# A change to a kernel

A Trainium2 kernel in raw Bass. Each change is traced through the code before it is run; then its result is given, and at the end why.

## The inputs

From the reference program:

~~~python
kernel_name = 'mk_flamingo_gated_d2_seqx_r4_6bc519'
~~~

The reference program's inputs, by name, type and shape:

~~~text
x: float32 [8, 512, 256]
ctx_1024: float32 [8, 512, 256]
fside_BxSx4_0: float32 [8, 512, 4]
g_xattn: float32 [2]
g_ffn: float32 [2]
L0_xattn_Wq: float32 [1024, 256]
L0_xattn_bq: float32 [1024]
L0_xattn_Wk: float32 [1024, 256]
L0_xattn_bk: float32 [1024]
L0_xattn_Wv: float32 [1024, 256]
L0_xattn_bv: float32 [1024]
L0_xattn_Wo: float32 [256, 1024]
L0_xattn_bo: float32 [256]
L0_xattn_Wg: float32 [16, 16]
L0_xattn_bg: float32 [16]
L0_ffn_in_proj_w: float32 [768, 256]
L0_ffn_in_proj_b: float32 [768]
L0_ffn_out_proj_w: float32 [256, 256]
L0_ffn_out_proj_b: float32 [256]
L0_ffn_ln1_g: float32 [256]
L0_ffn_ln1_b: float32 [256]
L0_ffn_ln2_g: float32 [256]
L0_ffn_ln2_b: float32 [256]
L0_ffn_wg: float32 [256, 8]
L0_ffn_w1: float32 [8, 256, 1024]
L0_ffn_b1: float32 [8, 1024]
L0_ffn_w2: float32 [8, 1024, 256]
L0_ffn_b2: float32 [8, 256]
L1_xattn_WQ: float32 [256, 256]
L1_xattn_bQ: float32 [256]
L1_xattn_WK: float32 [256, 256]
L1_xattn_bK: float32 [256]
L1_xattn_WV: float32 [256, 256]
L1_xattn_bV: float32 [256]
L1_xattn_Wl: float32 [256, 2048]
L1_xattn_bl: float32 [256]
L1_ffn_W_fc: float32 [1024, 256]
L1_ffn_W_proj: float32 [256, 1024]
~~~

## The kernel

This version passes the check below. Parts that the changes do not touch are left out, as marked.

~~~python
import math
from contextlib import ExitStack, contextmanager
import numpy as np
import concourse.bass as bass
from concourse import mybir
F32 = mybir.dt.float32
F16 = mybir.dt.float16
ALU = mybir.AluOpType
ACT = mybir.ActivationFunctionType
AXIS_X = mybir.AxisListType.X
P = 128
B, S, D = 8, 512, 256
C = D // P
T = B * S
H0, DK = 16, 64
PAIRS = H0 // 2
HG = H0 // 4
QB = S // P
NT = S // 32
KT = S // P
HM, DM = 4, 64
E, FF = 8, 1024
CAP = T // E
WAVE = 1000.0
TURN = 6.283185
ROUND = 12582912.0
WSCALE = 64.0
CLIP = 1e-6
EPS = 1e-5
MASKED = -1e30
SEP = 9
class Mark:
    def __init__(self, sem, value, order=0):
        self.sem, self.value, self.order = sem, value, order
def latest(marks):
    by_sem = {}
    for m in marks:
        if m is not None and (m.sem not in by_sem or by_sem[m.sem].order < m.order):
            by_sem[m.sem] = m
    return by_sem.values()
class Counter:
    def __init__(self, nc, name, table, prime=0):
        self.name, self.sem, self.table = name, nc.alloc_semaphore(name), table
        self.base, self.k, self.frames = prime, 0, []
        self.total = 0
    def enter(self, loop, i):
        per = self.table["per"].get((loop, self.name), 1)
        self.frames.append((loop, self.base, self.k, per, self.total))
        self.base, self.k = (self.base + self.k) + i * per if per else self.base + self.k, 0
    def leave(self, rounds):
        loop, base, k, _, _ = self.frames.pop()
        per = self.table["new_per"][(loop, self.name)] = self.k
        self.base, self.k = base, k + rounds * per
    def mark(self, ins, name=None, step=1):
        ins.then_inc(self.sem, step)
        self.k += step
        self.total += step
        if name is not None:
            self.table["new_names"][(self.name, name)] = self.k
        return Mark(self.sem, self.base + self.k, self.total)
    def now(self):
        return Mark(self.sem, self.base + self.k, self.total)
    def before(self, name):
        per, entered = self.frames[-1][3:]
        k = self.table["names"].get((self.name, name), 1) - per
        return Mark(self.sem, self.base + k, entered + k)
class Engine:
    def __init__(self, nc, name, eng, table, prime):
        self.e = eng
        self.count = Counter(nc, name, table, prime)
        if prime:
            eng.sem_inc(self.count.sem, prime)
    def wait(self, *marks):
        for m in latest(marks):
            self.e.wait_ge(m.sem, m.value)
    def __call__(self, ins_of, *marks, name=None):
        self.wait(*marks)
        return self.count.mark(ins_of(self.e), name)
def build(nc, table, io):
    o = io.__getitem__
    PRIME = 1200
# ... lines 82 to 85 left out
    dmas = {}
    def dma_counter(name):
        if name not in dmas:
            dmas[name] = Counter(nc, "dma_" + name, table)
            assert not loops, name
        return dmas[name]
    loops = []
    @contextmanager
    def loop(name, n):
        with nc.Fori(0, n) as i:
            loops.append(name)
            every = [pe.count, act.count, dve.count, pool.count, *dmas.values()]
            for c in every:
                c.enter(name, i)
            yield i
            for c in every:
                c.leave(n)
            loops.pop()
    def load(name, dst, src, *marks, eng=None):
        q = eng or nc.sync
        for m in latest(marks):
            q.wait_ge(m.sem, m.value)
        return dma_counter(name).mark(q.dma_start(dst, src), step=16)
    for name in ("const", "wx", "x", "xres", "ctx", "x1out", "z", "w1", "w2", "b1", "wb", "x1in0", "x1in1", "ctx10", "ctx11",
                 "out0", "out1"):
        dma_counter(name)
    def barrier():
        nc.all_engine_barrier()
    def sb(ctx, name, shape, dt=F32):
        return ctx.enter_context(nc.sbuf_tensor(name, shape, dt))
    x1_dram = nc.dram_tensor("x1_scratch", (B, C, P, S), F32, kind="Internal").ap()
    with ExitStack() as top:
        bank = [top.enter_context(nc.psum_tensor(f"bank{i}", [P, 512], F32)) for i in range(8)]
        ident = sb(top, "ident", [P, P])
# ... lines 120 to 124 left out
        def col(name, c=0):
            k = COLS.index((name, c))
            return cols[:, k:k + 1]
# ... lines 128 to 135 left out
        def matmul(out, pairs, *marks, name=None):
            pe.wait(*marks)
            for n, (lhsT, rhs) in enumerate(pairs):
                last = nc.tensor.matmul(out, lhsT, rhs, start=(n == 0), stop=(n == len(pairs) - 1))
            return pe.count.mark(last, name)
        def interleave(*streams):
            left = list(streams)
            while left:
                for pair in list(left):
                    for _ in range(pair[1]):
                        if next(pair[0], left) is left:
                            left.remove(pair)
                            break
        def layernorm(src, dst, sq, std, mean_ps, var_ps, ready, free, scale=None, shift=None,
                      shaped=lambda a: a):
            out = []
            for _ in layernorm_steps(src, dst, sq, std, mean_ps, var_ps, ready, free, scale, shift, shaped, out):
                pass
            return out
        def layernorm_steps(src, dst, sq, std, mean_ps, var_ps, ready, free, scale=None, shift=None,
                            shaped=lambda a: a, out=None):
            m_mean = matmul(mean_ps, [(ones_mean[:, :], src(c)) for c in range(C)], *ready, *free)
            yield
            m_sq = []
            for c in range(C):
                m_c = dve(lambda e: e.tensor_tensor(shaped(dst(c)), src(c), shaped(mean_ps), ALU.subtract), m_mean)
                m_sq.append(act(lambda e: e.activation(sq[:, c, :], dst(c), ACT.Square), m_c))
            yield
            m_var = matmul(var_ps, [(ones_mean[:, :], sq[:, c, :]) for c in range(C)], m_sq[-1])
            m_std = act(lambda e: e.activation(std[:, :], var_ps, ACT.Sqrt, bias=eps_col[:, 0:1]), m_var)
            yield
            m_r = dve(lambda e: e.reciprocal(std[:, :], std[:, :]), m_std)
            for c in range(C):
                m = dve(lambda e: e.tensor_tensor(dst(c), dst(c), std[:, :], ALU.mult), m_r)
                if scale is not None:
                    m = dve(lambda e: e.tensor_scalar(dst(c), dst(c), scale(c), shift(c), ALU.mult, ALU.add), m)
                out.append(m)
            yield
        with ExitStack() as ctx:
# ... lines 175 to 190 left out
            xres = sb(ctx, "xres", [P, C, S])
# ... lines 192 to 243 left out
            def load_next(b):
                load("x", xin[:, :, :], o("xT")[bass.ds(b, 1)].rearrange("o c p s -> p (o c) s"))
                load("x", box[:, :], o("boxT")[bass.ds(b, 1)].rearrange("o k s -> (o k) s"))
                load("ctx", cin[:, :, :], o("ctxT")[bass.ds(b, 1)].rearrange("o c p s -> p (o c) s"))
            def keys(banks):
                for i in range(PAIRS):
                    k = banks[i % 2]
                    m = matmul(bank[k][:, :], [(wk[:, c, i * P:(i + 1) * P], cin[:, c, :]) for c in range(C)],
                               dmas["ctx"].now(), bank_free[k])
                    bank_free[k] = act(lambda e: e.activation(kT[:, i, :], bank[k][:, :], ACT.Identity,
                                                              bias=col("bk", i)), m)
                    yield
            def values_by_key(banks):
                for i in range(2 * KT):
                    kt, n, k = i // 2, i % 2, banks[i % 2]
                    m = matmul(bank[k][:, :], [(cin[:, c, kt * P:(kt + 1) * P], wv[:, c, n * 512:(n + 1) * 512])
                                               for c in range(C)], dmas["ctx"].now(), bank_free[k])
                    bank_free[k] = act(lambda e: e.activation(vv[:, kt, n * 512:(n + 1) * 512], bank[k][:, :],
                                                              ACT.Copy), m)
                    yield
            def queries(banks, heads_read):
                m_xn = []
                yield from layernorm_steps(lambda c: xin[:, c, :], lambda c: xn[:, c, :], lnsq, std,
                                           bank[banks[0]][:, :], bank[banks[1]][:, :], [dmas["x"].now()],
                                           [bank_free[k] for k in banks], out=m_xn)
                for i in range(PAIRS):
                    k = banks[i % 2]
                    m = matmul(bank[k][:, :], [(wq[:, c, i * P:(i + 1) * P], xn[:, c, :]) for c in range(C)],
                               *m_xn, bank_free[k])
                    bank_free[k] = dve(lambda e: e.tensor_scalar(qT[:, i, :], bank[k][:, :], col("bq", i),
                                                                 DK ** -0.5, ALU.add, ALU.mult), m, *heads_read)
                    yield
# ... lines 276 to 287 left out
                def clip(j0):
                    for j in range(j0, j0 + 4):
                        m = act(lambda e: e.activation(feat32[:, j, 0, :], rb, ACT.Abs, bias=cen_b[:, 0, j:j + 1]))
                        m = dve(lambda e: e.tensor_scalar(feat32[:, j, 0, :], feat32[:, j, 0, :],
                                                          cen_b[:, 1, j:j + 1], 1e-3, ALU.mult, ALU.max), m)
                    return m
                def wrap(j0, m):
                    quad = slice(j0, j0 + 4)
                    m = dve(lambda e: e.tensor_scalar(feat32[:, quad, 0, :], feat32[:, quad, 0, :],
                                                      col("pix_freq"), None, ALU.mult), m)
                    m = dve(lambda e: e.tensor_scalar(feat32[:, quad, 1, :], feat32[:, quad, 0, :],
                                                      ROUND, -ROUND, ALU.add, ALU.add), m)
                    return dve(lambda e: e.tensor_tensor(feat32[:, quad, 0, :], feat32[:, quad, 0, :],
                                                         feat32[:, quad, 1, :], ALU.subtract), m)
# ... lines 302 to 376 left out
            def block_diagonals(g, q, *marks):
                s = g % 2
                act.wait(*marks)
                for h in range(2):
                    rows = slice(64 * h, 64 * h + 64)
                    src = qT[rows, 2 * g:2 * g + 2, bass.ds(q * P, P)].rearrange("p a (j i) -> p a j i", i=32)
                    act(lambda e: e.activation(qbd[rows, s, :, :, 32 * h:32 * h + 32], src, ACT.Copy))
                for h in range(4):
                    rows = slice(32 * h, 32 * h + 32)
                    src = sepA[rows, g, bass.ds(q * P, P)].rearrange("p (j i) -> p j i", i=32)
                    m = act(lambda e: e.activation(abd[rows, s, :, 32 * h:32 * h + 32], src, ACT.Copy))
                return m
            def transition(done, b):
                read = []
                last = project_out(done, read) if done is not None else iter(())
                next(last, None)
                interleave((features(b, [4, 5]), 2), (keys([2, 3]), 1), (last, 1), (values_by_key([4, 5]), 1),
                           (queries([6, 7], read), 1))
                block_diagonals(0, 0, dve.count.now())
                if done is not None:
                    m = dmas["x1out"].now()
                    nc.sync.wait_ge(m.sem, m.value)
                barrier()
            def attention_tiles():
                with loop("qblock", QB) as q:
                    NTILE = HG * QB
# ... lines 403 to 407 left out
                    def finish_tile(t):
                        s = t % 2
                        free = m_TR[t - 2] if t >= 2 else pe.count.before(f"tr{t + 14}")
                        m_stt[t] = dve(lambda e: e.scalar_tensor_tensor(
                            pb[:, s, :], Gb[s][:, :], CLIP * WSCALE, eb[:, s, :], ALU.max, ALU.mult,
                            accum_out=small[:, s, 0:1]), m_G[t], m_exp[t], free, name=f"stt{t}")
                        m = dve(lambda e: e.reciprocal(small[:, s, 1:2], small[:, s, 0:1]), m_stt[t])
                        m_P[t] = dve(lambda e: e.tensor_scalar(pb[:, s, :], pb[:, s, :], small[:, s, 1:2], None,
                                                               ALU.mult), m, name=f"P{t}")
                    def transpose_tile(t):
                        s, g, j = t % 2, t // QB, t % QB
                        free = m_ev[t - 2] if t >= 2 else act.count.before(f"ev{t + 14}")
                        pe.wait(m_P[t], free)
                        for kt in range(KT):
                            last = nc.tensor.transpose(Tb[s][:, kt * P:(kt + 1) * P],
# ... lines 423 to 425 left out
                        m_ev[t] = act(lambda e: e.activation(
                            ptT[:, g % 2, :, :, 32 * j:32 * j + 32],
                            Tb[s][:, :].rearrange("p (k h i) -> p k h i", k=KT, h=4), ACT.Copy),
                            m_TR[t], free, name=f"ev{t}")
                    def values(g):
                        out = Ob[g % 2]
                        pe.wait(m_ev[QB * g + QB - 1], m_ov.get(g - 2) or dve.count.before(f"ov{g + 2}"))
                        for a in range(2):
                            for kt in range(KT):
                                for h in range(2):
                                    hh = 2 * a + h
                                    last = nc.tensor.matmul(
                                        out[64 * h:64 * h + 64, a * P:(a + 1) * P],
                                        vv[:, kt, (4 * g + hh) * DK:(4 * g + hh + 1) * DK],
                                        ptT[:, g % 2, kt, hh, :], start=(kt == 0), stop=(kt == KT - 1))
                        m_pv[g] = pe.count.mark(last, f"pv{g}")
                        for a in range(2):
                            m_ov[g] = dve(lambda e: e.tensor_scalar(
                                qT[:, 2 * g + a, bass.ds(q * P, P)], out[:, a * P:(a + 1) * P],
                                col("bv", 2 * g + a), None, ALU.add), m_pv[g], name=f"ov{g}" if a else None)
                    for t in range(NTILE):
                        s, g, j = t % 2, t // QB, t % QB
                        if j == 0:
                            pe.wait(m_bd[g])
                        pe.wait(m_exp[t - 2] if t >= 2 else act.count.before(f"exp{t + 14}"))
                        for a in range(2):
                            last = nc.tensor.matmul(Sb[s][64 * a:64 * a + 64, :], qbd[:, g % 2, a, j, :],
                                                    kT[:, 2 * g + a, :], start=True, stop=True)
                        m_S[t] = pe.count.mark(last, f"S{t}")
                        grp = q * QB + j
                        pe.wait(m_stt[t - 2] if t >= 2 else dve.count.before(f"stt{t + 14}"))
                        nc.tensor.matmul(Gb[s][:, :], abd[:, g % 2, j, :], sepB[:, :], start=True, stop=False)
                        for f in range(2):
# ... lines 459 to 491 left out
            def attention():
                attention_tiles()
                barrier()
            def tiles_of(b, more):
                load("xres", xres[:, :, :], o("xT")[bass.ds(b, 1)].rearrange("o c p s -> p (o c) s"))
                if more:
                    load_next(b + 1)
                attention()
# ... lines 500 to 505 left out
            for _ in project_out(B - 1, []):
                pass
            nc.sync.wait_ge(dmas["x1out"].now().sem, dmas["x1out"].now().value)
            barrier()
        with ExitStack() as outer:
            y1T = sb(outer, "y1T", [P, C, T])
# ... lines 512 to 514 left out
            b12 = sb(outer, "b12", [E, D])
            with ExitStack() as ctx:
                w_in = sb(ctx, "w_in", [P, C, 3 * D])
                w_out = sb(ctx, "w_out", [P, C, D])
                mask = sb(ctx, "mask", [P, P])
                zin = sb(ctx, "zin", [P, C, B, 64])
                z = sb(ctx, "z", [P, C, 512])
                sq = sb(ctx, "sq", [P, C, 512])
                std = sb(ctx, "stdb", [P, 512])
                qk = sb(ctx, "qk", [P, 4, 4, P])
                vt = sb(ctx, "vt", [P, 4, D])
                sm = sb(ctx, "sm", [P, 2, HM, P])
                pt = sb(ctx, "pt", [P, 2, HM, P])
                stat = sb(ctx, "stat", [P, 2, 3, HM])
                oT = sb(ctx, "oT", [P, C, 512])
                yb = sb(ctx, "yb", [P, C, 512])
                w1e = sb(ctx, "w1e", [P, FF // P, D])
                w2e = sb(ctx, "w2e", [P, FF // P, D])
                b1e = sb(ctx, "b1e", [P, FF // P, E])
                load("wb", w_in[:, :, :], o("in_wT").rearrange("(c p) n -> p c n", p=P))
                load("wb", w_out[:, :, :], o("out_wT").rearrange("(c p) n -> p c n", p=P))
                load("wb", mask[:, :], o("mask"))
                load("wb", b12[:, :], o("b2"))
                barrier()
                with loop("experts", E) as x:
                    barrier()
                    a = load("w1", w1e[:, :, :], o("w1T")[bass.ds(x, 1)].rearrange("o (k p) d -> p (o k) d", p=P))
                    c_ = load("w2", w2e[:, :, :], o("w2")[bass.ds(x, 1)].rearrange("o (k p) d -> p (o k) d", p=P))
                    d_ = load("b1", b1e[:, :, :], o("b1x")[bass.ds(x, 1)].rearrange("o p k e -> p (o k) e"))
                    for c in range(C):
                        m = matmul(bank[c][:, 0:D], [(w1e[:, k, c * P:(c + 1) * P], w2e[:, k, :])
                                                     for k in range(FF // P)], a, c_)
                        act(lambda e: e.activation(w12[:, bass.ds(x, 1), c, :].rearrange("p o d -> p (o d)"),
                                                   bank[c][:, 0:D], ACT.Copy), m)
                    m = matmul(bank[2][0:E, 0:D], [(b1e[:, k, :], w2e[:, k, :]) for k in range(FF // P)], d_)
                    dve(lambda e: e.tensor_tensor(b12[:, :], b12[:, :], bank[2][0:E, 0:D], ALU.add), m,
                        dmas["wb"].now())
                barrier()
                with loop("mha", S // 64) as sblk:
                    barrier()
                    for c in range(C):
                        z_in = load("z", zin[:, c, :, :],
                                    x1_dram[:, c, :, bass.ds(sblk * 64, 64)].rearrange("b p s -> p b s"))
                    m_z = layernorm(lambda c: zin[:, c, :, :].rearrange("p b (t s) -> p t b s", t=4),
                                    lambda c: z[:, c, :], sq, std, bank[0][:, :], bank[1][:, :], [z_in], [],
                                    shaped=lambda a: a.rearrange("p (t b s) -> p t b s", t=4, b=B))
                    free = {}
                    for i in range(4):
                        k = 2 + i % 2
                        m = matmul(bank[k][:, :], [(w_in[:, c, i * P:(i + 1) * P], z[:, c, :]) for c in range(C)],
                                   *m_z, free.get(k))
                        free[k] = dve(lambda e: e.tensor_scalar(
                            qk[:, i, :, :].rearrange("p t n -> p (t n)"), bank[k][:, :], col("b_in", i),
                            DM ** -0.5 if i < 2 else 1.0, ALU.add, ALU.mult), m)
                    for t in range(4):
                        k = 4 + t % 2
                        m = matmul(bank[k][:, 0:D], [(z[:, c, t * P:(t + 1) * P], w_in[:, c, 2 * D:3 * D]) for c in range(C)],
                                   free.get(k))
                        free[k] = act(lambda e: e.activation(vt[:, t, :], bank[k][:, 0:D], ACT.Copy), m)
                    m_q = dve.count.now()
                    m_exp, m_pt, m_tr, m_pv, m_ov, m_sub = {}, {}, {}, {}, {}, {}
                    for t in range(4):
                        s = t % 2
                        pe.wait(m_q, m_sub.get(t - 2), free.get(2 + s), free.get(4 + s))
                        for h in range(HM):
                            rows = slice(64 * (h % 2), 64 * (h % 2) + 64)
                            last = nc.tensor.matmul(bank[s + 4 * (h % 2)][:, (h // 2) * P:(h // 2 + 1) * P],
                                                    qk[rows, h // 2, t, :], qk[rows, 2 + h // 2, t, :],
                                                    start=True, stop=True)
                        m = pe.count.mark(last)
                        for h in range(2):
                            m_sub[t] = dve(lambda e: e.tensor_tensor(
                                sm[:, s, h:HM:2, :],
                                bank[s + 4 * h][:, 0:2 * P].rearrange("p (h k) -> p h k", h=2),
                                mask[:, :].unsqueeze(1).to_broadcast([P, 2, P]), ALU.add), m,
                                m_tr.get(t - 2))
                        m = dve(lambda e: e.tensor_reduce(stat[:, s, 0, :], sm[:, s, :, :], AXIS_X, ALU.max),
# ... lines 592 to 595 left out
                            m_e = act(lambda e: e.activation(sm[:, s, h, :], sm[:, s, h, :], ACT.Exp,
                                                             bias=stat[:, s, 0, h:h + 1],
                                                             accum_out=stat[:, s, 1, h:h + 1]), m)
                        m = dve(lambda e: e.reciprocal(stat[:, s, 2, :], stat[:, s, 1, :]), m_e)
                        for h in range(HM):
                            m_p = dve(lambda e: e.tensor_scalar(sm[:, s, h, :], sm[:, s, h, :],
                                                                stat[:, s, 2, h:h + 1], None, ALU.mult), m)
                        pe.wait(m_p, m_pt.get(t - 2))
                        for h in range(HM):
                            last = nc.tensor.transpose(bank[2 + s][:, h * P:(h + 1) * P], sm[:, s, h, :],
                                                       ident[:, :])
                        m_tr[t] = pe.count.mark(last)
                        m_pt[t] = act(lambda e: e.activation(
                            pt[:, s, :, :], bank[2 + s][:, :].rearrange("p (h k) -> p h k", h=HM), ACT.Copy),
                            m_tr[t], m_pv.get(t - 2))
                        pe.wait(m_pt[t], m_ov.get(t - 2))
                        for h in range(HM):
                            last = nc.tensor.matmul(
                                bank[6 + s][64 * (h % 2):64 * (h % 2) + 64, (h // 2) * P:(h // 2 + 1) * P],
                                vt[:, t, h * DM:(h + 1) * DM], pt[:, s, h, :], start=True, stop=True)
                        m_pv[t] = pe.count.mark(last)
                        for c in range(C):
                            m_ov[t] = dve(lambda e: e.tensor_scalar(
                                oT[:, c, t * P:(t + 1) * P], bank[6 + s][:, c * P:(c + 1) * P],
                                col("b_in", 4 + c), None, ALU.add), m_pv[t])
                    for c in range(C):
                        m = matmul(bank[4 + c][:, :], [(w_out[:, i, c * P:(c + 1) * P], oT[:, i, :])
                                                       for i in range(C)], m_ov[3])
                        m_r = dve(lambda e: e.scalar_tensor_tensor(z[:, c, :], bank[4 + c][:, :], col("b_out", c),
                                                                   z[:, c, :], ALU.add, ALU.add), m)
                    layernorm(lambda c: z[:, c, :], lambda c: yb[:, c, :], sq, std, bank[0][:, :],
                              bank[1][:, :], [m_r], [], lambda c: col("ln1_g", c), lambda c: col("ln1_b", c))
                    for c in range(C):
                        y_v = y1T[:, c, :].rearrange("p (b s) -> p b s", b=B)[:, :, bass.ds(sblk * 64, 64)]
                        dve(lambda e: e.tensor_copy(y_v.rearrange("p b (t s) -> p t b s", t=4),
                                                    yb[:, c, :].rearrange("p (t b s) -> p t b s", t=4, b=B)),
                            dve.count.now())
                barrier()
            with ExitStack() as ctx:
                wg = sb(ctx, "wg", [P, C, E])
                tri = sb(ctx, "tri", [P, P])
                ones = sb(ctx, "ones", [P, P])
                rank = sb(ctx, "rank", [P, E])
                ys = sb(ctx, "ys", [P, C, S])
                NTT = T // P
# ... lines 641 to 647 left out
                dve(lambda e: e.memset(ones[:, :], 1.0))
                nc.sync.wait_ge(m_w.sem, m_w.value)
                barrier()
                with loop("logits", B) as b:
                    for c in range(C):
                        m = dve(lambda e: e.tensor_copy(ys[:, c, :], y1T[:, c, bass.ds(b * S, S)]),
                                pe.count.before("lg"), name="ys")
                    pe.wait(m, dve.count.before("lgc"))
                    for t in range(KT):
                        for c in range(C):
# ... lines 658 to 664 left out
                def chain(ins_of):
                    return dve(ins_of, dve.count.now())
# ... lines 667 to 676 left out
                m = act(lambda e: e.activation(wrk[:, :, :], wrk[:, :, :], ACT.Exp), m_hot)
                dve.wait(m)
                chain(lambda e: e.tensor_reduce(top1[:, :, 0], wrk[:, :, :], AXIS_X, ALU.add))
                chain(lambda e: e.reciprocal(top1[:, :, 0], top1[:, :, 0]))
                flat = "p t e -> p (t e)"
                m_in = matmul(bank[0][:, 0:NTT * E], [(tri[:, :], hot[:, :, :].rearrange(flat))], m_hot)
                m_tot = matmul(bank[1][:, 0:NTT * E], [(ones[:, :], hot[:, :, :].rearrange(flat))])
                dve.wait(m_tot)
                chain(lambda e: e.memset(pre[0][:, 0:1, :], 0.0))
                chain(lambda e: e.tensor_copy(pre[0][:, 1:NTT, :].rearrange(flat), bank[1][:, 0:(NTT - 1) * E]))
# ... lines 687 to 700 left out
            with ExitStack() as ctx:
# ... lines 702 to 709 left out
                def flat(a):
                    return a[:, :, :].rearrange("p c s -> p (c s)")
                class Stream:
                    def __init__(self, n):
                        self.n, self.bank = n, bank[4 * n:4 * n + 4]
                        for name, shape in (("xb", [P, C, S]), ("cb", [P, C, S]), ("cs", [P, KT, E]),
                                            ("cT", [E, S]), ("wide", [P, 4, S]), ("yn", [P, C, S]),
                                            ("sq", [P, C, S]), ("std", [P, S]), ("q1", [P, C, S]),
                                            ("k1", [P, C, S]), ("v1", [P, KT, D]), ("st1", [P, 2, 4]),
                                            ("pT1", [P, KT, S]), ("x3", [P, C, S]), ("y", [P, C, S]),
                                            ("mem", [P, C, S])):
                            self.__dict__[name] = sb(ctx, f"{name}_{n}", shape)
                        self.spikes_done = None
# ... lines 723 to 728 left out
                for i, part in enumerate(wl_in):
                    v = part[:, :, :].rearrange("p h (c n) -> p h c n", c=C)
                    m_w = load("wb", v, wl_dram[:, 4 * i:4 * i + 4])
                    wl8 += [v[:, h] for h in range(4)]
                nc.sync.wait_ge(m_w.sem, m_w.value)
                barrier()
                dve(lambda e: e.tensor_tensor(wls[:, :, :], wl8[0], wl8[1], ALU.add))
# ... lines 736 to 738 left out
                barrier()
                def layer1(st, b):
                    xb, cb, cs, cT, yn, sq, std, q1, k1, v1, st1, pT1 = (
                        st.xb, st.cb, st.cs, st.cT, st.yn, st.sq, st.std, st.q1, st.k1, st.v1, st.st1, st.pT1)
# ... lines 743 to 746 left out
                    m = dve(lambda e: e.tensor_copy(cs[:, :, :], coef[:, bass.ds(b * KT, KT), :]))
                    pe.wait(m)
                    for t in range(KT):
                        last = nc.tensor.transpose(bk[0][0:E, t * P:(t + 1) * P], cs[:, t, :], ident[:, :])
# ... lines 751 to 754 left out
                    ye = [st.wide[:, 0:2, :], st.wide[:, 2:4, :]]
                    pe.wait(m_cT)
                    for c in range(C):
                        nc.tensor.matmul(acc[c][:, :], b12[:, c * P:(c + 1) * P], cT[:, :], start=True, stop=False)
                    m_w, m_a = {}, {}
                    yv = [y1T[:, c, bass.ds(b * S, S)] for c in range(C)]
                    def weigh(x):
                        k = x % 2
                        m = matmul(bk[k][:, :], [(ident[0:E, x:x + 1].to_broadcast([E, P]), cT[:, :])], m_w.get(x - 2), m_cT)
                        for c in range(C):
                            m_w[x] = dve(lambda e: e.tensor_tensor(ye[k][:, c, :], yv[c], bk[k][:, :], ALU.mult),
                                         m, m_a.get(x - 2))
                    weigh(0)
                    for x in range(E):
                        if x + 1 < E:
                            weigh(x + 1)
                        pe.wait(m_w[x])
                        for c in range(C):
                            for i in range(C):
# ... lines 774 to 797 left out
                    for _ in layernorm_steps(lambda c: r[:, c, :], lambda c: yn[:, c, :], sq, std, bk[0][:, :],
# ... lines 799 to 801 left out
                        yield
                    dve.wait(x_in)
                    for c in range(C):
                        m = dve(lambda e: e.scalar_tensor_tensor(xb[:, c, :], yn[:, c, :], TF0, xb[:, c, :],
# ... lines 806 to 822 left out
                    def softmax(t):
                        s = t % 2
                        m_S[t] = matmul(bk[s][:, :], [(q1[:, c, t * P:(t + 1) * P], k1[:, c, :])
                                                      for c in range(C)], m_q, m_v, m_e.get(t - 2))
                        m = dve(lambda e: e.tensor_reduce(st1[:, s, 0:1], bk[s][:, :], AXIS_X, ALU.max), m_S[t],
                                m_e.get(t - 2))
                        m = dve(lambda e: e.tensor_scalar(st1[:, s, 1:2], st1[:, s, 0:1], -1.0, None, ALU.mult), m)
                        m_e[t] = act(lambda e: e.activation(p1[:, s, :], bk[s][:, :], ACT.Exp,
                                                            bias=st1[:, s, 1:2], accum_out=st1[:, s, 2:3]),
                                     m, m_tr.get(t - 2))
                    def normalise(t):
                        s = t % 2
                        m = dve(lambda e: e.reciprocal(st1[:, s, 3:4], st1[:, s, 2:3]), m_e[t])
                        m_p[t] = dve(lambda e: e.tensor_scalar(p1[:, s, :], p1[:, s, :], st1[:, s, 3:4], None,
                                                               ALU.mult), m)
                    def turn(t):
                        s = t % 2
                        pe.wait(m_p[t], free[2 + s])
                        for kt in range(KT):
                            last = nc.tensor.transpose(bk[2 + s][:, kt * P:(kt + 1) * P],
                                                       p1[:, s, kt * P:(kt + 1) * P], ident[:, :])
                        m_tr[t] = pe.count.mark(last)
                        m_ev[t] = free[2 + s] = act(lambda e: e.activation(
                            pT1[:, :, t * P:(t + 1) * P],
                            bk[2 + s][:, :].rearrange("p (k i) -> p k i", k=KT), ACT.Copy), m_tr[t])
# ... lines 848 to 877 left out
                    def project(i):
                        pe.wait(m_h[i], free[2], free[3])
                        for c in range(C):
                            last = nc.tensor.matmul(bk[2 + c][:, :], wpr[:, i, c * P:(c + 1) * P], hb[:, i % 4, :],
                                                    start=(i == 0), stop=(i == FF // P - 1))
                        m_pr[i] = pe.count.mark(last)
# ... lines 884 to 895 left out
                    for c in range(C):
                        dve(lambda e: e.tensor_copy(st.y[:, c, :], bk[2 + c][:, :]), m_pr[FF // P - 1])
                def spikes(st, b):
                    y, mem = flat(st.y), flat(st.mem)
                    now = dve.count.now
# ... lines 901 to 915 left out
                def both_spikes(done):
                    for st in streams:
                        yield from spikes(st, 2 * done + st.n)
                def pair(n, done):
                    a, b = (layer1(st, 2 * n + st.n) for st in streams)
                    sp = both_spikes(done) if done is not None else iter(())
                    for _ in range(LAG):
                        next(a)
                        next(sp, None)
                    interleave((a, 1), (b, 1), (sp, 1))
                    for st in streams:
                        if done is not None:
                            nc.sync.wait_ge(st.spikes_done.sem, st.spikes_done.value)
                        st.spikes_done = None
                    barrier()
# ... lines 931 to 935 left out
                for st in streams:
                    nc.sync.wait_ge(st.spikes_done.sem, st.spikes_done.value)
                barrier()
LAG = 8
COLS = [(n, c) for n, k in (("bq", 8), ("bk", 8), ("bv", 8), ("bo", 2), ("b_in", 6), ("b_out", 2),
                            ("ln1_g", 2), ("ln1_b", 2), ("ln2_g", 2), ("ln2_b", 2), ("L1bq", 2), ("L1bk", 2),
                            ("L1bv", 2), ("L1bl", 2), ("pix_freq", 1), ("sep_freq", 1), ("phase1", 1),
                            ("phase2", 1), ("a_high", 1), ("a_low", 1), ("b_high", 1), ("b_low", 1),
                            ("quarter", 1)) for c in range(k)]
def shape_constants():
# ... lines 946 to 948 left out
    const = {"ident": np.eye(P, dtype=f), "fold": (p[:, None] % 32 == p[None, :] % 32).astype(f),
             "tri": (p[:, None] <= p[None, :]).astype(f),
             "rank": np.tile(np.arange(E, 0, -1, dtype=f), (P, 1)),
# ... lines 952 to 955 left out
    col = {}
# ... lines 957 to 975 left out
def kernel(**inputs):
# ... lines 977 to 979 left out
    const, col = shape_constants()
    def chunks(a):
        return a.reshape(-1, P).T
    def features_first(a):
        return np.ascontiguousarray(a.transpose(0, 2, 1)).reshape(B, C, P, S)
# ... lines 985 to 1009 left out
    b1x = np.zeros((E, P, FF // P, E), np.float32)
# ... lines 1011 to 1023 left out
    def program(table):
        nc = bacc.Bacc("TRN2", target_bir_lowering=False, num_devices=1)
        io = {k: nc.dram_tensor("in_" + k, a.shape, mybir.dt.from_np(a.dtype), kind="ExternalInput").ap()
              for k, a in arrays.items()}
        io["out"] = nc.dram_tensor("out_0", (B, C, P, S), F32, kind="ExternalOutput").ap()
        build(nc, table, io)
        return nc
# ... lines 1031 to 1040 left out
~~~

## The check

Each version is built for the chip and then run in the instruction-level simulator with its race detector on. The run must end, and the outputs must be finite and agree with the reference within bounds. A version can fail by a data race, a semaphore race, a deadlock, NaN or inf, wrong values, a read of memory that it has not written, or a refusal by the build. The simulator fills memory that was never written with NaN and refuses most reads of bytes that still belong to an earlier tile.

## Change 1, to the kernel above

~~~diff
--- before.py
+++ after.py
@@ -106,7 +106,7 @@
         for m in latest(marks):
             q.wait_ge(m.sem, m.value)
         return dma_counter(name).mark(q.dma_start(dst, src), step=16)
-    for name in ("const", "wx", "x", "xres", "ctx", "x1out", "z", "w1", "w2", "b1", "wb", "x1in0", "x1in1", "ctx10", "ctx11",
+    for name in ("const", "wx", "x", "xres", "ctx", "x1out", "w1", "wb", "x1in0", "x1in1", "ctx10", "ctx11",
                  "out0", "out1"):
         dma_counter(name)
     def barrier():
@@ -517,75 +517,93 @@
                 w_in = sb(ctx, "w_in", [P, C, 3 * D])
                 w_out = sb(ctx, "w_out", [P, C, D])
                 mask = sb(ctx, "mask", [P, P])
-                zin = sb(ctx, "zin", [P, C, B, 64])
-                z = sb(ctx, "z", [P, C, 512])
-                sq = sb(ctx, "sq", [P, C, 512])
-                std = sb(ctx, "stdb", [P, 512])
-                qk = sb(ctx, "qk", [P, 4, 4, P])
-                vt = sb(ctx, "vt", [P, 4, D])
-                sm = sb(ctx, "sm", [P, 2, HM, P])
-                pt = sb(ctx, "pt", [P, 2, HM, P])
-                stat = sb(ctx, "stat", [P, 2, 3, HM])
-                oT = sb(ctx, "oT", [P, C, 512])
-                yb = sb(ctx, "yb", [P, C, 512])
-                w1e = sb(ctx, "w1e", [P, FF // P, D])
-                w2e = sb(ctx, "w2e", [P, FF // P, D])
-                b1e = sb(ctx, "b1e", [P, FF // P, E])
                 load("wb", w_in[:, :, :], o("in_wT").rearrange("(c p) n -> p c n", p=P))
                 load("wb", w_out[:, :, :], o("out_wT").rearrange("(c p) n -> p c n", p=P))
                 load("wb", mask[:, :], o("mask"))
-                load("wb", b12[:, :], o("b2"))
-                barrier()
-                with loop("experts", E) as x:
-                    barrier()
-                    a = load("w1", w1e[:, :, :], o("w1T")[bass.ds(x, 1)].rearrange("o (k p) d -> p (o k) d", p=P))
-                    c_ = load("w2", w2e[:, :, :], o("w2")[bass.ds(x, 1)].rearrange("o (k p) d -> p (o k) d", p=P))
-                    d_ = load("b1", b1e[:, :, :], o("b1x")[bass.ds(x, 1)].rearrange("o p k e -> p (o k) e"))
+                m_wb = load("wb", b12[:, :], o("b2"))
+                for c in range(C):
+                    load("wb", y1T[:, c, :].rearrange("p (b s) -> p b s", b=B),
+                         x1_dram[:, c, :, :].rearrange("b p s -> p b s"))
+                w1e = [sb(ctx, f"w1e{i}", [P, FF // P, D]) for i in range(2)]
+                w2e = [sb(ctx, f"w2e{i}", [P, FF // P, D]) for i in range(2)]
+                b1e = [sb(ctx, f"b1e{i}", [P, FF // P, E]) for i in range(2)]
+                def load_expert(x, i):
+                    load("w1", w1e[i][:, :, :], o("w1T")[bass.ds(x, 1)].rearrange("o (k p) d -> p (o k) d", p=P))
+                    load("w1", w2e[i][:, :, :], o("w2")[bass.ds(x, 1)].rearrange("o (k p) d -> p (o k) d", p=P))
+                    m = load("w1", b1e[i][:, :, :], o("b1x")[bass.ds(x, 1)].rearrange("o p k e -> p (o k) e"))
+                    return m
+                def multiply_expert(x, i, loaded):
+                    pe.wait(loaded)
                     for c in range(C):
-                        m = matmul(bank[c][:, 0:D], [(w1e[:, k, c * P:(c + 1) * P], w2e[:, k, :])
-                                                     for k in range(FF // P)], a, c_)
+                        m = matmul(bank[c][:, 0:D], [(w1e[i][:, k, c * P:(c + 1) * P], w2e[i][:, k, :])
+                                                     for k in range(FF // P)])
                         act(lambda e: e.activation(w12[:, bass.ds(x, 1), c, :].rearrange("p o d -> p (o d)"),
                                                    bank[c][:, 0:D], ACT.Copy), m)
-                    m = matmul(bank[2][0:E, 0:D], [(b1e[:, k, :], w2e[:, k, :]) for k in range(FF // P)], d_)
+                    m = matmul(bank[2][0:E, 0:D], [(b1e[i][:, k, :], w2e[i][:, k, :]) for k in range(FF // P)])
                     dve(lambda e: e.tensor_tensor(b12[:, :], b12[:, :], bank[2][0:E, 0:D], ALU.add), m,
-                        dmas["wb"].now())
-                barrier()
-                with loop("mha", S // 64) as sblk:
+                        dve.count.now())
+                def expert(x, i, more=True):
+                    loaded = dmas["w1"].now()
+                    pe.wait(loaded)
+                    if more:
+                        load_expert(x + 1, 1 - i)
+                    multiply_expert(x, i, None)
                     barrier()
-                    for c in range(C):
-                        z_in = load("z", zin[:, c, :, :],
-                                    x1_dram[:, c, :, bass.ds(sblk * 64, 64)].rearrange("b p s -> p b s"))
-                    m_z = layernorm(lambda c: zin[:, c, :, :].rearrange("p b (t s) -> p t b s", t=4),
-                                    lambda c: z[:, c, :], sq, std, bank[0][:, :], bank[1][:, :], [z_in], [],
-                                    shaped=lambda a: a.rearrange("p (t b s) -> p t b s", t=4, b=B))
+                load_expert(0, 0)
+                dve.wait(m_wb)
+                expert(0, 0)
+                with loop("experts", E // 2 - 1) as n:
+                    expert(2 * n + 1, 1)
+                    expert(2 * n + 2, 0)
+                expert(E - 1, 1, False)
+                class Stream:
+                    def __init__(self, n):
+                        self.n, self.bank = n, bank[4 * n:4 * n + 4]
+                        for name, shape in (("z", [P, C, 512]), ("sq", [P, C, 512]), ("std", [P, 512]),
+                                            ("qk", [P, 4, 4, P]),
+                                            ("vt", [P, 4, D]), ("sm", [P, 2, HM, P]), ("pt", [P, 2, HM, P]),
+                                            ("stat", [P, 2, 3, HM]), ("oT", [P, C, 512]), ("yb", [P, C, 512])):
+                            self.__dict__[name] = sb(ctx, f"mha_{name}{n}", shape)
+                mha_streams = []
+                def mha(st, sblk):
+                    z, sq, std, qk, vt, sm, pt, stat, oT, yb = (
+                        st.z, st.sq, st.std, st.qk, st.vt, st.sm, st.pt, st.stat, st.oT, st.yb)
+                    bk = st.bank
+                    place = [y1T[:, c, :].rearrange("p (b s) -> p b s", b=B)[:, :, bass.ds(sblk * 64, 64)]
+                             .rearrange("p b (t s) -> p t b s", t=4) for c in range(C)]
+                    m_z = []
+                    yield from layernorm_steps(
+                        lambda c: place[c], lambda c: z[:, c, :], sq, std, bk[0][:, :], bk[1][:, :], [], [],
+                        shaped=lambda a: a.rearrange("p (t b s) -> p t b s", t=4, b=B), out=m_z)
                     free = {}
                     for i in range(4):
                         k = 2 + i % 2
-                        m = matmul(bank[k][:, :], [(w_in[:, c, i * P:(i + 1) * P], z[:, c, :]) for c in range(C)],
+                        m = matmul(bk[k][:, :], [(w_in[:, c, i * P:(i + 1) * P], z[:, c, :]) for c in range(C)],
                                    *m_z, free.get(k))
-                        free[k] = dve(lambda e: e.tensor_scalar(
-                            qk[:, i, :, :].rearrange("p t n -> p (t n)"), bank[k][:, :], col("b_in", i),
+                        m_q = free[k] = dve(lambda e: e.tensor_scalar(
+                            qk[:, i, :, :].rearrange("p t n -> p (t n)"), bk[k][:, :], col("b_in", i),
                             DM ** -0.5 if i < 2 else 1.0, ALU.add, ALU.mult), m)
-                    for t in range(4):
-                        k = 4 + t % 2
-                        m = matmul(bank[k][:, 0:D], [(z[:, c, t * P:(t + 1) * P], w_in[:, c, 2 * D:3 * D]) for c in range(C)],
-                                   free.get(k))
-                        free[k] = act(lambda e: e.activation(vt[:, t, :], bank[k][:, 0:D], ACT.Copy), m)
-                    m_q = dve.count.now()
-                    m_exp, m_pt, m_tr, m_pv, m_ov, m_sub = {}, {}, {}, {}, {}, {}
-                    for t in range(4):
+                        k = i % 2
+                        m = matmul(bk[k][:, 0:D], [(z[:, c, i * P:(i + 1) * P], w_in[:, c, 2 * D:3 * D])
+                                                   for c in range(C)], free.get(k))
+                        m_v = free[k] = act(lambda e: e.activation(vt[:, i, :], bk[k][:, 0:D], ACT.Copy), m)
+                        yield
+                    m_sm, m_pt, m_tr, m_pv, m_ov, m_sub = {}, {}, {}, {}, {}, {}
+                    def scores(t):
                         s = t % 2
-                        pe.wait(m_q, m_sub.get(t - 2), free.get(2 + s), free.get(4 + s))
+                        half = slice(s * 2 * P, (s + 1) * 2 * P)
+                        pe.wait(m_q, m_sub.get(t - 2), m_v)
                         for h in range(HM):
                             rows = slice(64 * (h % 2), 64 * (h % 2) + 64)
-                            last = nc.tensor.matmul(bank[s + 4 * (h % 2)][:, (h // 2) * P:(h // 2 + 1) * P],
+                            at = s * 2 * P + (h // 2) * P
+                            last = nc.tensor.matmul(bk[h % 2][:, at:at + P],
                                                     qk[rows, h // 2, t, :], qk[rows, 2 + h // 2, t, :],
                                                     start=True, stop=True)
                         m = pe.count.mark(last)
                         for h in range(2):
                             m_sub[t] = dve(lambda e: e.tensor_tensor(
                                 sm[:, s, h:HM:2, :],
-                                bank[s + 4 * h][:, 0:2 * P].rearrange("p (h k) -> p h k", h=2),
+                                bk[h][:, half].rearrange("p (h k) -> p h k", h=2),
                                 mask[:, :].unsqueeze(1).to_broadcast([P, 2, P]), ALU.add), m,
                                 m_tr.get(t - 2))
                         m = dve(lambda e: e.tensor_reduce(stat[:, s, 0, :], sm[:, s, :, :], AXIS_X, ALU.max),
@@ -596,41 +614,69 @@
                             m_e = act(lambda e: e.activation(sm[:, s, h, :], sm[:, s, h, :], ACT.Exp,
                                                              bias=stat[:, s, 0, h:h + 1],
                                                              accum_out=stat[:, s, 1, h:h + 1]), m)
-                        m = dve(lambda e: e.reciprocal(stat[:, s, 2, :], stat[:, s, 1, :]), m_e)
+                        m_sm[t] = m_e
+                    def normalise(t):
+                        s = t % 2
+                        m = dve(lambda e: e.reciprocal(stat[:, s, 2, :], stat[:, s, 1, :]), m_sm[t])
+                        m_sm[t] = dve(lambda e: e.tensor_tensor(
+                            sm[:, s, :, :], sm[:, s, :, :],
+                            stat[:, s, 2, :].unsqueeze(2).to_broadcast([P, HM, P]), ALU.mult), m)
+                    def turn(t):
+                        s = t % 2
+                        pe.wait(m_sm[t], m_pt.get(t - 1), m_q)
                         for h in range(HM):
-                            m_p = dve(lambda e: e.tensor_scalar(sm[:, s, h, :], sm[:, s, h, :],
-                                                                stat[:, s, 2, h:h + 1], None, ALU.mult), m)
-                        pe.wait(m_p, m_pt.get(t - 2))
-                        for h in range(HM):
-                            last = nc.tensor.transpose(bank[2 + s][:, h * P:(h + 1) * P], sm[:, s, h, :],
-                                                       ident[:, :])
+                            last = nc.tensor.transpose(bk[2][:, h * P:(h + 1) * P], sm[:, s, h, :], ident[:, :])
                         m_tr[t] = pe.count.mark(last)
                         m_pt[t] = act(lambda e: e.activation(
-                            pt[:, s, :, :], bank[2 + s][:, :].rearrange("p (h k) -> p h k", h=HM), ACT.Copy),
+                            pt[:, s, :, :], bk[2][:, :].rearrange("p (h k) -> p h k", h=HM), ACT.Copy),
                             m_tr[t], m_pv.get(t - 2))
+                    def values(t):
+                        s = t % 2
                         pe.wait(m_pt[t], m_ov.get(t - 2))
                         for h in range(HM):
+                            at = s * 2 * P + (h // 2) * P
                             last = nc.tensor.matmul(
-                                bank[6 + s][64 * (h % 2):64 * (h % 2) + 64, (h // 2) * P:(h // 2 + 1) * P],
+                                bk[3][64 * (h % 2):64 * (h % 2) + 64, at:at + P],
                                 vt[:, t, h * DM:(h + 1) * DM], pt[:, s, h, :], start=True, stop=True)
                         m_pv[t] = pe.count.mark(last)
                         for c in range(C):
                             m_ov[t] = dve(lambda e: e.tensor_scalar(
-                                oT[:, c, t * P:(t + 1) * P], bank[6 + s][:, c * P:(c + 1) * P],
+                                oT[:, c, t * P:(t + 1) * P],
+                                bk[3][:, s * 2 * P + c * P:s * 2 * P + (c + 1) * P],
                                 col("b_in", 4 + c), None, ALU.add), m_pv[t])
+                    for t in range(4 + 2):
+                        if t < 4:
+                            scores(t)
+                        if 1 <= t < 5:
+                            normalise(t - 1)
+                            turn(t - 1)
+                        if t >= 2:
+                            values(t - 2)
+                        yield
                     for c in range(C):
-                        m = matmul(bank[4 + c][:, :], [(w_out[:, i, c * P:(c + 1) * P], oT[:, i, :])
-                                                       for i in range(C)], m_ov[3])
-                        m_r = dve(lambda e: e.scalar_tensor_tensor(z[:, c, :], bank[4 + c][:, :], col("b_out", c),
+                        m = matmul(bk[c][:, :], [(w_out[:, i, c * P:(c + 1) * P], oT[:, i, :])
+                                                 for i in range(C)], m_ov[3])
+                        m_r = dve(lambda e: e.scalar_tensor_tensor(z[:, c, :], bk[c][:, :], col("b_out", c),
                                                                    z[:, c, :], ALU.add, ALU.add), m)
-                    layernorm(lambda c: z[:, c, :], lambda c: yb[:, c, :], sq, std, bank[0][:, :],
-                              bank[1][:, :], [m_r], [], lambda c: col("ln1_g", c), lambda c: col("ln1_b", c))
+                    yield
+                    m_y = []
+                    yield from layernorm_steps(
+                        lambda c: z[:, c, :], lambda c: yb[:, c, :], sq, std, bk[2][:, :], bk[3][:, :], [m_r], [],
+                        lambda c: col("ln1_g", c), lambda c: col("ln1_b", c), out=m_y)
                     for c in range(C):
-                        y_v = y1T[:, c, :].rearrange("p (b s) -> p b s", b=B)[:, :, bass.ds(sblk * 64, 64)]
-                        dve(lambda e: e.tensor_copy(y_v.rearrange("p b (t s) -> p t b s", t=4),
-                                                    yb[:, c, :].rearrange("p (t b s) -> p t b s", t=4, b=B)),
-                            dve.count.now())
+                        dve(lambda e: e.tensor_copy(place[c], yb[:, c, :].rearrange("p (t b s) -> p t b s", t=4, b=B)),
+                            m_y[c])
+                for i in range(2):
+                    mha_streams.append(Stream(i))
+                x1_here = dmas["wb"].now()
+                nc.sync.wait_ge(x1_here.sem, x1_here.value)
                 barrier()
+                with loop("mha", S // 128) as n:
+                    a, b = (mha(st, 2 * n + st.n) for st in mha_streams)
+                    for _ in range(MHA_LAG):
+                        next(a)
+                    interleave((a, 1), (b, 1))
+                    barrier()
             with ExitStack() as ctx:
                 wg = sb(ctx, "wg", [P, C, E])
                 tri = sb(ctx, "tri", [P, P])
@@ -936,6 +982,7 @@
                 for st in streams:
                     nc.sync.wait_ge(st.spikes_done.sem, st.spikes_done.value)
                 barrier()
+MHA_LAG = 4
 LAG = 8
 COLS = [(n, c) for n, k in (("bq", 8), ("bk", 8), ("bv", 8), ("bo", 2), ("b_in", 6), ("b_out", 2),
                             ("ln1_g", 2), ("ln1_b", 2), ("ln2_g", 2), ("ln2_b", 2), ("L1bq", 2), ("L1bk", 2),
~~~

### Trace

1. Hunks, in order.
 - DMA counters "z", "w2" and "b1" go; "w1" now carries all the expert loads.
 - Setup: `m_wb` is the mark after the b12 load, and two more "wb" loads bring `x1_dram` into y1T.
 - Experts: w1e, w2e and b1e become pairs. Expert 0 is peeled, the loop runs 3 trips of two experts, and expert 7 is peeled. Banks 0 to 2 are used.
 - mha: two Stream objects use banks 0-3 and 4-7. Scores use halves of bk[0] and bk[1], transposes use bk[2], and values use halves of bk[3]. `place` is a view of y1T, read and later written.
 - Normalisation becomes one broadcast `tensor_tensor`.
 - The loop runs `S // 128` = 4 trips, with `MHA_LAG = 4`.

2. Space. Per partition, y1T takes 32 KiB. The paired expert weights take 16 + 16 + 0.5 KiB, and w_in, w_out and mask take 8.5 KiB. Each stream has z 4, sq 4, std 2, qk 8, vt 4, sm 4, pt 4, oT 4, yb 4 KiB and a small stat, about 38 KiB, so 76 KiB for two. With w12 at 16 KiB (its shape follows from its use), the sum is about 165 KiB plus constants. The Trainium skill's SBUF page gives about 208 KiB usable, so no shortage shows.

3. Who fills y1T before mha reads it? `x1_dram[:, c, :, :].rearrange("b p s -> p b s")` matches y1T's `(b s)` view. The attention phase ends with a sync wait on x1out and a barrier, so the source is complete. Before mha, `x1_here = dmas["wb"].now()` covers all six wb loads, 96 relative to the phase. Sync waits for it and a barrier follows. Waiting for the full total cannot be met early, so this closes.

4. The wait for b12. The wb loads are w_in 16, w_out 32, mask 48, b12 64, then y1T c=0 at 80 and c=1 at 96. `m_wb` is 64, and `dve.wait(m_wb)` waits for `>= 64`. Can something else supply part of that 64? The y1T loads are issued on sync straight after b12, with no wait or barrier between. All six DMAs can therefore be in flight while the DVE waits. The Trainium skill's DMA page states that completion is not FIFO per issuing engine, and that two in-flight DMAs sharing one semaphore let a later one's early engine increments fill the count. For example, 16+16+16 from the first three, 10 from b12 and 6 from y1T also make 64. The wait passes while part of b12 is missing. In the old code the wait was `dmas["wb"].now()`, with b12 as the last wb load, hence the full total. This suspicion leads to a fault.

5. Expert 0. `load_expert(0, 0)` makes three DMAs on w1: 16, 32, 48. `expert(0, 0)` takes `loaded` = 48 and emits `pe.wait(loaded)`. Only PE executes that wait. `load_expert(x + 1, 1 - i)` goes to `nc.sync`, which has no wait after the first three loads. Sync issues loads four to six at once, so up to 96 increments may be outstanding while PE waits for 48. Increments from w1e[1] can replace missing ones from b1e[0] or w2e[0]. Writing `pe.wait` before the load in the source does not hold back sync, since these are separate instruction streams.

6. Does the barrier repair this in later trips? Loop trip n=0, expert 1: `loaded` = 96. The barrier closing expert 0 waits for engines, and PE had waited only for 48, so loads four to six may still be running. After that barrier sync issues loads seven to nine (up to 144) without waiting for 96. The same ambiguity exists. The middle trip n=1, expert 3, waits for 192 with 240 reachable. Expert 7 waits for 384 = 8 * 48 with no further load, so only this last wait is a full total. The Counter values themselves are right: the loop frame gives 96 added per trip.

7. Slot reuse in the experts. Expert 1 loads slot 0, which expert 0's matmuls read. The barrier after expert 0 lies between, and act and DVE evacuations are waited on by the engines' part in the barrier as elsewhere in this kernel. No additional fault is needed from this place. The b12 add waits for `dve.count.now()`, so the read-modify-write chain is ordered.

8. The mha start. In the layernorm, bk[0] is the mean and bk[1] the variance. The first q matmul waits on `*m_z`, which follows the DVE reads of the mean and the ACT read of the variance. The vt matmuls into bk[0] and bk[1] come later on PE, so they are covered. The last vt activation is `m_v`, waited on in `scores`; `m_q` is the last DVE mark of qk. Both close.

9. Score halves. scores(0) writes columns 0:256 of bk[0] and bk[1], and DVE reads them. scores(1) waits on `m_q`, `m_sub.get(-1)` = None and `m_v`. Is anything ordering it after `m_sub[0]`? `turn(0)`, whose `m_sm` implies it, is emitted after scores(1). So PE may write columns 256:512 of bk[0] while DVE reads columns 0:256 of that bank. The PSUM page says disjoint columns in one bank and quadrant still collide. This is a second, later hazard. The values in bk[3] show the same pattern between values(1) and `m_ov[0]`.

10. Other mha points. The normalising broadcast has both inputs in SBUF starting at partition 0. `turn` waits on `m_pt.get(t - 1)`, so bk[2] is evacuated first. The final projection waits on `m_ov[3]`. Since turn(3) waited on `m_sm[3]`, the score readers of bk[0] and bk[1] are done. The write `place[c]` comes after z was formed, and the other stream uses other columns. No cycle of waits is visible.

11. Weighing. The first fault in execution is in the phase set-up: the DVE wait for 64 on wb with 96 in flight, and the PE wait for 48 on w1 with 96 in flight. Both are waits that different increments can meet, and they are present in the structure whatever the timing. The bank overlap in mha comes later, and stale weights or b12 would be a consequence of the semaphore fault. The forecast is a semaphore race.

Verdict before the run: it fails with a semaphore race (chance of passing: 9 in 100).

### Result

The version failed with a semaphore race.

~~~text
SemaphoreRace: PE (I-4908) waits for semaphore $110 dma_w1 >= 48, which can be met by SP (I-4900) (incremented it to 16), SP (I-4901) (incremented it to 32), SP (I-4902) (incremented it to 48) and also by SP (I-4905) (incremented it to 64), SP (I-4906) (incremented it to 80), SP (I-4907) (incremented it to 96): on hardware the wait may pass after either.
~~~

## Trying a fix

Step 5 found it: I-4908 is the PE wait on `loaded` (48), I-4900 to I-4902 the three loads it counts, I-4905 to I-4907 the unheld prefetch. SP must wait for `loaded` before prefetching. Step 4's `dve.wait(m_wb)` has the same slip and needs the full total.

~~~diff
--- before.py
+++ after.py
@@ -547,9 +547,10 @@
                     pe.wait(loaded)
                     if more:
+                        nc.sync.wait_ge(loaded.sem, loaded.value)
                         load_expert(x + 1, 1 - i)
                     multiply_expert(x, i, None)
                     barrier()
                 load_expert(0, 0)
-                dve.wait(m_wb)
+                dve.wait(dmas["wb"].now())
                 expert(0, 0)
                 with loop("experts", E // 2 - 1) as n:
~~~

Each prefetch increment now follows all increments that PE's wait counts, in the peeled experts and in the loop, and the prefetch still precedes the multiplication in the code. The DVE wait covers all six wb loads. No count or space changes, and SP waits only on loads already issued, so no cycle arises. The shared banks of step 9 remain untouched: a check that flags disjoint columns of one bank would fail there. Chance of passing: 77 in 100.

The patched version failed with a data race.

~~~text
PsumBankConflict: PSUM bank conflict (core 0): PE WRITE(bank0) and the earlier DVE READ(bank0) both use PSUM bank 0, partitions 0-31, and nothing orders them: the earlier instruction is DVE instruction #3930 and engine PE is only synchronized with DVE instructions through #3929. Two engines may not access one 2048-byte PSUM bank within the same 32-partition quadrant at the same time, reads included and whether or not their bytes overlap (here partitions 0-127 on DVE and 0-127 on PE): the bank is one single-ported RAM per partition and the hardware does not arbitrate. On trn2 the NEFF runs to completion and NRT reports TRAINIUM_NC_ERROR_TYPE_PSUM_COLLISION (NRT_EXEC_COMPLETED_WITH_ERR, code 1004), a colliding read can return corrupted data and a colliding Activation or DVE write is mostly dropped; measured for every pairing of a PE write, an Activation read or write and a DVE read or write in one block, clean across quadrants and across banks. Order the two with a semaphore wait, or put them on different banks. (neuron-cc's scheduler fences such pairs, in a pass concourse does not run
~~~

### A second try, on top of the first

The semaphore race is gone; the bank overlap of step 9, which it hid, now shows. The message puts a PE write after DVE #3930, a read of bank 0 over partitions 0-127, with PE synchronized only through #3929. That fits stream 0: with `MHA_LAG = 4`, the `tensor_scalar` or `tensor_tensor` marks in stream 1's `m_z` precede scores(0)'s first addition of the mask, and stream 1's q matmul makes PE wait on `m_z`. PE then reaches scores(1), whose `m_sub.get(t - 2)` is None, and writes columns 256:512 of bk[0] beside the read of 0:256. Halves of one bank are not two buffers. The repair must make PE wait for the previous tile's read. `m_sub[t - 1]` marks the second addition of the mask, so it covers both banks. `values` has the same slip in bk[3] and needs `m_ov[t - 1]`.

~~~diff
--- before.py
+++ after.py
@@ -594,5 +594,5 @@
                         s = t % 2
                         half = slice(s * 2 * P, (s + 1) * 2 * P)
-                        pe.wait(m_q, m_sub.get(t - 2), m_v)
+                        pe.wait(m_q, m_sub.get(t - 1), m_v)
                         for h in range(HM):
                             rows = slice(64 * (h % 2), 64 * (h % 2) + 64)
@@ -634,5 +634,5 @@
                     def values(t):
                         s = t % 2
-                        pe.wait(m_pt[t], m_ov.get(t - 2))
+                        pe.wait(m_pt[t], m_ov.get(t - 1))
                         for h in range(HM):
                             at = s * 2 * P + (h // 2) * P
~~~

Both waits name marks of tiles emitted earlier, and those DVE reads depend only on earlier PE work, so no cycle arises. Later marks cover the older ones on the same semaphore, so nothing is lost. Within a trip the other bank hand-overs of mha are ordered: bk[2] by `m_pt` and `m_q`, the projections by `m_ov[3]`, the last layernorm by `m_r`. Space and counts stay. The remaining risk is a fault later in the run that the message's early stop hides. Chance of passing: 86 in 100.

The patched version passed the check.

The last run confirms that the message's bank conflict is gone. The patch, which was not run on a chip, cures both faults. It gives up writing scores(1) beside the DVE read of scores(0), and b12's adds now wait for the y1T loads too. The `dve.wait` and bk[3] hunks were not tested alone. "`tensor_scalar` or `tensor_tensor` marks" is false: without scale, `m_z` holds only `tensor_tensor` marks.

## Why change 1 failed

The rule for the first fault is in the message, and the Trainium skill's DMA page gives its ground: completion is not FIFO per issuing engine, and DMAs in flight on one semaphore can fill each other's count. An increment that a wait did not count is safe when ordered after the wait, or after the increments that it counted. Before the change "w1", "w2" and "b1" each carried one load per trip, and PE waited for all three before the barrier that preceded the next ones.

The second fault falls under the PSUM page's rule: two engines may not use one bank and 32-partition quadrant at once, even at disjoint columns. Before the change successive tiles alternated between banks, `bank[s + 4 * (h % 2)]` for scores and `bank[6 + s]` for values, so a wait for tile t - 2 was enough.

By that DMA page a chip could be harmed by the first fault too: PE could multiply weights that have not landed (not run).

The trace in hindsight. Step 5 decided the first run, with the right values 48 and 96. Step 6's "loads seven to nine (up to 144)" and expert 3's 192 against 240 recount correctly. Step 4's wb wait, 64 with 96 in flight, is a second race of the same kind that no message named; the patched version makes that wait the full total.

Step 9's overlap between scores(1) and the reads of `m_sub[0]` fits the second message, and the run passed once it was ordered. Its "The values in bk[3] show the same pattern between values(1) and `m_ov[0]`" is false: `turn(2)` comes before values(1) on PE and waits for `m_sm[2]`, a DVE mark later than `m_ov[0]`. The open pair was values(3) and `m_ov[2]`: no turn lies between values(2) and values(3), and values(3) waited only for `m_pt[3]` and `m_ov[1]`. The patched version orders it, though no run showed it.

Step 2 rested partly on w12's unprinted shape. Step 7 leaned on the barrier for the evacuations.

To carry over. When loads are prefetched into alternating slots, check whether the issuing queue itself waits before the next slot's loads; if only the consumer waits, and nothing (such as a barrier) orders those loads after its wait or after the increments that it counts, one shared DMA semaphore makes a partial count ambiguous. When two PSUM buffers become halves of one bank, check that each write is ordered, by its own wait or through others, after the earlier reads of the other half by another engine.
